# A change to a kernel

A Trainium2 kernel in raw Bass for eight cores. Each change is traced through the code before it is run; then its result is given, and at the end why.

## The inputs

The reference program's inputs, by name, type and shape, before any split over the cores:

~~~text
L0_attn_hidden_states: float32 [2, 1024, 256]
L0_attn_Wq: float32 [256, 256]
L0_attn_Wk: float32 [256, 64]
L0_attn_Wv: float32 [256, 64]
L0_attn_Wo: float32 [256, 256]
L0_ffn_w1: float32 [704, 256]
L0_ffn_w2: float32 [704, 256]
L0_ffn_w3: float32 [256, 704]
L1_attn_wq: float32 [2048, 256]
L1_attn_wk: float32 [512, 256]
L1_attn_wv: float32 [512, 256]
L1_attn_wo: float32 [256, 2048]
L1_ffn_w1: float32 [1024, 256]
L1_ffn_b1: float32 [1024]
L1_ffn_w2: float32 [256, 1024]
L1_ffn_b2: float32 [256]
~~~

## The kernel

This version passes the check below. Parts that the changes do not touch are left out, as marked.

~~~python
from contextlib import ExitStack
import numpy as np
import concourse.bass as bass
from concourse import mybir
F32 = mybir.dt.float32
F16 = mybir.dt.float16
U32 = mybir.dt.uint32
ALU = mybir.AluOpType
ACT = mybir.ActivationFunctionType
AX = mybir.AxisListType
CORES = 8
P = 128
B, S, DM = 2, 1024, 256
CPR = CORES // B
OWN = S // CPR
WIN = 32
SO = WIN + OWN
ROWS = (P, P, WIN)
COL0 = (WIN, WIN + P, 0)
NT = len(ROWS)
ORDER = (0, 2, 1)
NOWN = OWN // P
GROUPS = ((0, WIN + P), (WIN + P, SO))
GTILES = ((0, 2), (1,))
NG = len(GROUPS)
GN = GROUPS[0][1]
NK = S // P
KC = DM // P
EPS = 1e-5
BANK = 512
H0, KV0, D0 = 16, 4, 16
G0 = H0 // KV0
HD0 = H0 + KV0
QKV0 = (H0 + 2 * KV0) * D0
QD = 32
GQC = [G0 * (b - a) for a, b in GROUPS]
MT = [(g, j, i) for g in range(NG) for j in range(KV0) for i in range(GQC[g] // P)]
NH = GQC[0] // P
GJ = [(g, j) for g in range(NG) for j in range(KV0)]
NST = len(GJ) * NK
QTILES = -(-SO // P)
TW = 4 * D0
F0 = 704
FC0 = [P] * (F0 // P) + [F0 % P]
NF0 = len(FC0)
H1, KV1, D1 = 32, 8, 64
G1 = H1 // KV1
QB = 32
NQB = P // QB
LQ = NQB * G1 * QB
NM = NQB * G1
GP1 = KV1 // 2
NU = NOWN * GP1
NR = KV1 * D1
F1 = 1024
NF1 = F1 // P
U_PIECES = 8
MASKED = -60000.0
PROJ = [(0, None), (2, None)] + [(0, u) for u in range(GP1)] + [(1, None)] + [(1, GP1 + u) for u in range(GP1)]
NPJ = len(PROJ)
def build(nc, x_in, cos0, sin0, cos1, sin1, ident, pick, mask, wqkv0, wo0, w1, w2, w3,
          wq1, wk1, wv1, wo1, f1w1, f1b1, f1w2, f1b2, out):
    ctx = ExitStack()
    with ctx:
        def sb(name, shape, dt=F32):
            return ctx.enter_context(nc.sbuf_tensor(name, shape, dt))
        def sem(name):
            return ctx.enter_context(nc.semaphore(name))
        psum = ctx.enter_context(nc.psum_tensor("psum", [P, 8, BANK], F32))
        def bank(i):
            return psum[:, i, :]
        def bank16(i):
            return psum[:, i, :].bitcast(F16)
        def shared(name, words):
            area = sb(name, [P, words])
            def part():
                at = [0]
                def cut(cols, dt=F32):
                    n = cols if dt == F32 else cols // 2
                    a = area[:, at[0]:at[0] + n]
                    at[0] += n
                    assert at[0] <= words, (name, at[0], words)
                    return a if dt == F32 else a.bitcast(dt)
                return cut
            return part
        id32 = sb("id32", [P, P])
        id16 = sb("id16", [P, P], F16)
# ... lines 88 to 93 left out
        wqkv0_s = sb("wqkv0_s", [P, KC, QKV0])
        wo0_s = sb("wo0_s", [P, KV0, DM])
        wq1_s = sb("wq1_s", [P, KC, H1 * D1])
        wk1_s = sb("wk1_s", [P, KC, NR])
# ... lines 98 to 110 left out
        NLN = NK + 2 * NT + NOWN
# ... lines 112 to 130 left out
        NFR = 4
# ... lines 132 to 134 left out
        cut = area1()
        QTf = cut(H0 * SO, F16)
        QT = [QTf[:, H0 * a:H0 * b].rearrange("p (h s) -> p h s", h=H0) for a, b in GROUPS]
        KT = cut(KV0 * S, F16).rearrange("p (h s) -> p h s", h=KV0)
        V0 = cut(NK * KV0 * QD).rearrange("p (t g d) -> p t g d", t=NK, g=KV0)
        PR = 4
        prob0 = cut(PR * G0 * GN).rearrange("p (r n) -> p r n", r=PR)
        cut = area1()
        sT = cut(2 * LQ).rearrange("p (r n) -> p r n", r=2)
        sE = cut(2 * LQ).rearrange("p (r n) -> p r n", r=2)
        PT = cut(2 * LQ).rearrange("p (r n) -> p r n", r=2)
# ... lines 146 to 154 left out
        QR = 3
        qk32 = cut(QR * HD0 * D0).rearrange("p (r h d) -> p r h d", r=QR, h=HD0)
        ropeA = cut(HD0 * 8).rearrange("p (h d) -> p h d", h=HD0)
        ropeB = cut(HD0 * 8).rearrange("p (h d) -> p h d", h=HD0)
        T16 = cut(QR * HD0 * TW, F16).rearrange("p (r h d) -> p r h d", r=QR, h=HD0)
        cut = area3()
        hid = cut(NFR * GN).rearrange("p (r n) -> p r n", r=NFR)
        hlo = cut(8 * SO, F16).rearrange("p (f n) -> p f n", f=8)
        on = sb("on", [P, KV0, SO])
        mneg = sb("mneg", [P, len(MT) + 2 * NH], F16)
        warm = sb("warm", [P, BANK], F16)
        vals = sb("vals", [P, NT, NR])
        less16 = sb("less16", [P, 2 * KC * F1 // U_PIECES], F16)
# ... lines 168 to 179 left out
        xk_loaded = [sem(f"xk_loaded{i}") for i in range(4)]
        ident_loaded = sem("ident_loaded")
        loaded = sem("loaded")
# ... lines 183 to 185 left out
        wo0_zeroed = sem("wo0_zeroed")
# ... lines 187 to 198 left out
        q_zeroed = sem("q_zeroed")
        k_filled = sem("k_filled")
        prep = sem("prep")
# ... lines 202 to 205 left out
        rstd_ready = sem("rstd_ready")
# ... lines 207 to 221 left out
        half_ready = sem("half_ready")
# ... lines 223 to 277 left out
        MM = pe.matmul
        LN_ORDER = [(0, t) for t in range(NK)] + [(1, 0), (1, 2), (2, 0), (2, 2), (1, 1), (2, 1), (3, 0), (3, 1)]
        def ln_index(use, t):
            return LN_ORDER.index((use, t))
        def ln_stats(e, use, t):
            i = ln_index(use, t)
            rows = P if use == 0 else ROWS[t]
            src = xk[:, t, :] if use == 0 else x[0:rows, t, :]
            dve.bn_stats(stats[0:rows, i, :], src).then_inc(stat_done, 1)
            e.wait_ge(stat_done, i + 1)
            dve.bn_aggr(mv[0:rows, i, :], stats[0:rows, i, :]).then_inc(var_ready, 1)
        def ln_pow(e, use, t, n=1):
            i = ln_index(use, t)
            rows = P if use == 0 else ROWS[t]
            r = rstd[0:rows, i:i + n]
            e.wait_ge(var_ready, i + n)
            pool.tensor_scalar(r, mv[0:rows, i:i + n, 1], EPS, None, ALU.add).then_inc(eps_added, n)
            e.wait_ge(eps_added, i + n)
            pool.tensor_tensor(r, r, mhalf[0:rows, 0:n], ALU.pow).then_inc(rstd_ready, n)
        def ln_norm(e, use, t):
            i = ln_index(use, t)
            rows = P if use == 0 else ROWS[t]
            e.wait_ge(rstd_ready, i + 1)
            if use >= 2:
                e.wait_ge(xn_moved, ln_index(use - 1, t) + 1)
            src, dst = (xk[:, t, :], xkn[:, t, :]) if use == 0 else (x[0:rows, t, :], xn[0:rows, t, :])
            dve.tensor_scalar(dst, src, mv[0:rows, i, 0:1], rstd[0:rows, i:i + 1], ALU.subtract, ALU.mult).then_inc(xn_ready, 1)
        def ln_turn(e, use, t, dst):
            rows = P if use == 0 else ROWS[t]
            src = xkn[:, t, :] if use == 0 else xn[0:rows, t, :]
            e.wait_ge(xn_ready, ln_index(use, t) + 1)
            for k in range(KC):
                last = pe.transpose(dst[:, k, :], src[:, k * P:(k + 1) * P], id32[0:rows, 0:rows])
            last.then_inc(xn_moved, 1)
        THR_STEPS = 5
        SB = KV0 * NK
        EARLY_SLOTS = (
            "half half half half half max max row max max max max row max max max out max max row max max max out "
            "max max row max max max max out row max max max ").split()
        LATE_SLOTS = (
            "row out max max max out max row max max max out max row out out ").split()
        SINGLE = {("row", 0): 6, ("row", 5): 4, ("out", 3): 0, ("out", 4): 4, ("row", 6): 3, ("out", 5): 3, ("row", 7): 0,
# ... lines 320 to 332 left out
        def max_tiles(r):
            return [m for m in range(len(MT)) if MT[m][0:2] == GJ[r]]
        nth = [[s[0] for s in slots[:n + 1]].count(kind) for n, (kind, _, _) in enumerate(slots)]
        def emptied(n):
            kind = slots[n][0]
            signal = {"half": half_done, "max": max_done, "row": mrow_moved, "out": o_done}[kind]
            return signal, nth[n] + (NH if kind == "half" else 0)
        def last_use(b, before):
            return max(n for n in range(before) if slots[n][2] == b)
        def half_bank(i):
            return 7 if i % 2 else 5
        def query_pieces(u):
            for g, (a, b) in enumerate(GROUPS):
                lo, hi = max(a, u * P), min(b, (u + 1) * P)
                if lo < hi:
                    yield g, lo - a, hi - a, lo - u * P
        def exp_count(step, part=0):
            return 2 * step + part if step < SB else 2 * SB + step - SB
        def score_bank(step, part=0):
            return 4 + (2 * step + part) % 3 if step < SB else 5 + (step - SB) % 2
        def group_size(step):
            a, b = GROUPS[GJ[step // NK][0]]
            return b - a
        WO_BANK = {0: 2, 2: 3, 1: 4}
        TURN_BANK = (3, 5)
        UP_BANKS = ((4, 2), (6, 7))
        DOWN_BANK = {0: 3, 2: 4, 1: 7}
        def up_index(layer, g, f):
            return NF0 * g + f if layer == 0 else 2 * NF0 + NF1 * g + f
        def columns(layer, g):
            return GROUPS[g] if layer == 0 else (COL0[g], COL0[g] + P)
        def split_high(e, layer, g):
            a, b = columns(layer, g)
            src = bank(TURN_BANK[g] if layer == 0 else 2)[:, 0:KC * (b - a)].rearrange("p (k s) -> p k s", k=KC)
            e.wait_ge(xn_moved, ln_index(1, GTILES[g][-1]) + 1 if layer == 0 else ln_index(3, g) + 1)
            act.copy(xhi[:, :, a:b], src).then_inc(hi2_done, 1)
        def split_low(e, layer, g):
            a, b = columns(layer, g)
            src = bank(TURN_BANK[g] if layer == 0 else 2)[:, 0:KC * (b - a)].rearrange("p (k s) -> p k s", k=KC)
            e.wait_ge(hi2_done, 2 * layer + g + 1)
            dve.tensor_tensor(xlo[:, :, a:b], src, xhi[:, :, a:b], ALU.subtract).then_inc(lo2_done, 1)
# ... lines 374 to 387 left out
        def up1_bank(g, f):
            return UP1_BANKS[(NF1 * g + f) % len(UP1_BANKS)]
        def minus_max(e, engine, u):
            e.wait_ge(mb_done, u + 1)
            if u >= 2:
                e.wait_ge(pT_done, u - 1)
            engine.tensor_tensor(sE[:, u % 2, :].rearrange("p (m c) -> p m c", c=QB),
                                 sT[:, u % 2, :].rearrange("p (m c) -> p m c", c=QB),
                                 mboth[:, u % 2, :].unsqueeze(2).to_broadcast([P, NM, QB]), ALU.subtract).then_inc(sub_done, 1)
        def normalise(e, engine, u):
            e.wait_ge(rc_done, u + 1)
            v = sE[:, u % 2, :].rearrange("p (m c) -> p m c", c=QB)
            engine.tensor_tensor(v, v, sboth[:, u % 2, :].unsqueeze(2).to_broadcast([P, NM, QB]), ALU.mult).then_inc(nrm_done, 1)
        V_ORDER = (0, 2, 1)
        VP = tuple((q, part, ev) for q in range(NQB) for part in range(2) for ev in range(2))
        def value_moves(i):
            t = V_ORDER[i]
            first = NQB * t if t < NOWN else -1
            return [(q, part, ev, first + q + part) for q, part, ev in VP
                    if q < ROWS[t] // QB and 0 <= first + q + part < NOWN * NQB]
        V_MOVES = [16 * len(value_moves(i)) for i in range(NT)]
        RAW_W = [wk1_s[:]] + [wq1_s[:, :, g * NR:(g + 1) * NR] for g in range(GP1)]
        RAW_W.insert(2, wv1_s[:])
        V_PIECE = 2
        def weight_piece(u):
            g = None if u is None else u % GP1
            return 0 if g is None else (1 if g == 0 else g + 2)
        def weight_halves(n):
            if n == 0:
                return halves0[:, :, 0, :], halves0[:, :, 1, :]
            both = RAW_W[n - 1].bitcast(F16)
            return both[:, :, 0:NR], both[:, :, NR:2 * NR]
        def weight_high(e, n):
            if n == 0:
                e.wait_ge(l1_loaded, 16 * 6)
            else:
                e.wait_ge(wl_done, n)
            act.copy(weight_halves(n)[0], RAW_W[n]).then_inc(wh_done, 1)
        def weight_low(e, n):
            e.wait_ge(wh_done, n + 1)
            high, low = weight_halves(n)
            pool.tensor_tensor(low, RAW_W[n], high, ALU.subtract).then_inc(wl_done, 1)
        @block.sync
        def _(e):
            def loads(signal, *pairs):
                for dst, src in pairs:
                    e.dma_start(dst, src).then_inc(signal, 16)
            for i in range(4):
                loads(xk_loaded[i], (xk[:, 2 * i:2 * i + 2, :],
                                     x_in[2 * i * P:2 * (i + 1) * P, :].rearrange("(t p) d -> p t d", p=P)))
            loads(rawt_loaded,
                  (raw1.rearrange("p (k f) -> p k f", k=KC), w1.rearrange("(k p) f -> p k f", p=P)),
                  (raw2.rearrange("p (k f) -> p k f", k=KC), w2.rearrange("(k p) f -> p k f", p=P)),
                  (raw3.rearrange("p (k f) -> p k f", f=DM)[:, 0:5, :], w3[0:640, :].rearrange("(k p) f -> p k f", p=P)),
                  (raw3[0:64, 5 * DM:], w3[640:704, :]))
            loads(rawu_loaded,
                  (raw4.rearrange("p (k f) -> p k f", k=KC), f1w1.rearrange("(k p) f -> p k f", p=P)),
                  (raw5.rearrange("p (k f) -> p k f", f=DM), f1w2.rearrange("(k p) f -> p k f", p=P)))
            loads(x_loaded, (pick_s[:], pick), (x[:, 0:NOWN, :], x_in[WIN:SO, :].rearrange("(t p) d -> p t d", p=P)),
                  (x[0:WIN, NOWN, :], x_in[0:WIN, :]))
            e.wait_ge(wo0_zeroed, 1)
            for h in range(G0):
                loads(wo0_loaded, (wo0_s[QD * h:QD * h + D0, :, :],
                                   wo0.rearrange("(j h d) f -> h d j f", h=G0, d=D0)[h]))
            loads(l1_loaded,
                  (mask16[:].rearrange("p a n -> p (a n)"), mask),
                  (c1[:].rearrange("p t c -> p (t c)"), cos1),
                  (s1[:].rearrange("p t a c -> p (t a c)"), sin1),
                  (wk1_s[:], wk1.rearrange("(k p) f -> p k f", p=P)),
                  (wq1_s[:], wq1.rearrange("(k p) f -> p k f", p=P)),
                  (wv1_s[:], wv1.rearrange("(k p) f -> p k f", p=P)))
            loads(wo1_loaded,
                  (wo1_s[:], wo1.rearrange("(k p) f -> p k f", p=P)),
                  (b1c[:], f1b1),
                  (b2r[:], f1b2.rearrange("(a n) -> a n", a=1).to_broadcast([P, DM])))
            for i in range(NT):
                e.wait_ge(vp_moved, i + 1)
                if i == 0:
                    e.wait_ge(vb_zeroed, 1)
                for q, part, ev, b in value_moves(i):
                    quad = QB * (2 * part + ev)
                    loads(vb_placed[i], (Vb[quad:quad + QB, b, :, ev * D1:(ev + 1) * D1],
                                         vals[QB * q:QB * q + QB, i, :].rearrange("p (g e d) -> p g e d", e=2, d=D1)[:, :, ev, :]))
            for t in range(NOWN):
                e.wait_ge(xd_res, t + 1)
                e.dma_start(out[t * P:(t + 1) * P, :], x[:, t, :]).then_inc(x_stored, 16)
            e.wait_ge(x_stored, 16 * NOWN)
        @block.tensor
        def _(e):
            def queries(m):
                g, j, i = MT[m]
                return QT[g][:, G0 * j:G0 * j + G0, :].rearrange("p h s -> p (h s)")[:, i * P:(i + 1) * P]
            def half(m, second, b):
                MM(bank(b), queries(m), KT[:, MT[m][1], second * BANK:(second + 1) * BANK], start=True, stop=True).then_inc(half_ready, 1)
            e.wait_ge(warm_zeroed, 1)
            def keep_warm(n, b):
                for _ in range(n):
                    MM(bank(b), warm[:, 0:P], warm[:], start=True, stop=True)
            keep_warm(14, 7)
            e.wait_ge(ident_loaded, 16)
            def turn_keys(t):
                if t >= 2:
                    e.wait_ge(xT_ready, t - 1)
                ln_turn(e, 0, t, bank(t % 2)[:, 0:KC * P].rearrange("p (k s) -> p k s", k=KC))
            def qkv0(u):
                e.wait_ge(xT_ready, u + 1)
                if u >= 2:
                    e.wait_ge(rope_mul, u - 1)
                    e.wait_ge(v0_out, u - 1)
                if u == 0:
                    e.wait_ge(loaded, 16 * 3)
                first = 0 if u < QTILES else H0 * D0
                for k in range(KC):
                    last = MM(bank(2 + u % 2)[:, first:QKV0], xkT[:, k, u * P:(u + 1) * P], wqkv0_s[:, k, first:],
                              start=(k == 0), stop=(k == KC - 1))
                last.then_inc(qkv_ready, 1)
            def turn_qk(u):
                if u == 0:
                    e.wait_ge(id16_done, 1)
                e.wait_ge(lo_done, u + 1)
                groups = ((4, 0, 8, qa_ready, qa_moved), (5, 8, 16, qb_ready, qb_moved), (6, 16, 20, kT_ready, kT_moved))
                for o, h0, h1, ready, moved in groups[0 if u < QTILES else 2:]:
                    rows = min(P, SO - u * P) if o < 6 else P
                    if u >= 1:
                        e.wait_ge(moved, u)
                    for h in range(h0, h1):
                        last = pe.transpose(bank16(o)[0:TW, (h - h0) * P:(h - h0) * P + rows],
                                            T16[0:rows, u % QR, h, :], id16[0:rows, 0:rows])
                    last.then_inc(ready, 1)
            def first_half(i):
                if i == 0:
                    e.wait_ge(q_zeroed, 1)
                    e.wait_ge(k_filled, 2)
                    e.wait_ge(qa_moved, QTILES)
                    e.wait_ge(qb_moved, QTILES)
                    e.wait_ge(kT_moved, NK // 2)
                if i >= 2:
                    e.wait_ge(half_done, i - 1)
                half(i, 0, half_bank(i))
            def slot(n):
                kind, which, b = slots[n]
                before = [] if kind == "row" and which == 0 else [m for m in range(n) if slots[m][2] == b or (b == 1 and slots[m][0:3:2] == ("max", 0))]
                if before:
                    signal, value = emptied(before[-1])
                    e.wait_ge(signal, value)
                if (kind, which) == ("row", 5):
                    e.wait_ge(exp_done, exp_count(SB))
                if (kind, which) in (("row", 6), ("out", 5)):
                    e.wait_ge(lo2_done, 1)
                if n == 0:
                    e.wait_ge(kT_moved, NK)
                    e.wait_ge(rope_mul, NK)
                    e.wait_ge(v0_out, NK)
                if kind == "half":
                    half(which, 1, b)
                elif kind == "max":
                    kv = MT[which][1]
                    for part in range(2):
                        last = MM(bank(b + part), queries(which), KT[:, kv, part * BANK:(part + 1) * BANK], start=True, stop=True)
                    last.then_inc(max_ready, 1)
                elif kind == "row":
                    if which == 0:
                        e.wait_ge(comb_done, 1)
                    else:
                        e.wait_ge(max_done, max_tiles(which)[-1] + 1 - NH)
                    dst = psum[TW:TW + 1, b, :].bitcast(F16)
                    for i, m in enumerate(max_tiles(which)):
                        last = MM(dst[:, i * P:(i + 1) * P], mneg[:, m:m + 1], id16[:],
                                  start=True, stop=True, is_transpose=True, tile_position=(0, TW))
                    last.then_inc(mrow_ready, 1)
                else:
                    n = group_size(NK * which)
                    if which == 0:
                        e.wait_ge(x_loaded, 16 * 3)
                    e.wait_ge(osum_done, which + 1)
                    MM(bank(b)[:, 0:n], pick_s[:], osum[:, 0:n], start=True, stop=True).then_inc(den_ready, 1)
            def scores0(step, part):
                r, kt = divmod(step, NK)
                g, j = GJ[r]
                if kt == 0 and part == 0:
                    e.wait_ge(mrow_moved, r + 1)
                used = [exp_count(n, i) for n in range(max(0, step - 2), step) for i in range(2 if n < SB else 1)
                        if score_bank(n, i) == score_bank(step, part)]
                if used:
                    e.wait_ge(exp_done, used[-1] + 1)
                first, heads = (G0 * j + 2 * part, 2) if g == 0 else (G0 * j, G0)
                q = QT[g][:, first:first + heads, :].rearrange("p h s -> p (h s)")
                MM(bank(score_bank(step, part))[:, 0:heads * group_size(step)], KT[:, j, kt * P:(kt + 1) * P], q,
                   start=True, stop=True).then_inc(st_ready, 1)
            def products(step):
                r, kt = divmod(step, NK)
                n = group_size(step)
                if kt == 0 and r >= 1:
                    e.wait_ge(osum_done, r)
                e.wait_ge(exp_done, exp_count(step + 1))
                for h in range(G0):
                    last = MM(psum[QD * h:QD * h + QD, 7, 0:n], V0[:, kt, GJ[r][1], :], prob0[:, step % PR, h * n:(h + 1) * n],
                              start=(kt == 0), stop=(kt == NK - 1), tile_position=(0, QD * h))
                last.then_inc(pv_done, 1)
            def out0(t, j):
                last = MM(bank(WO_BANK[t])[0:ROWS[t], 0:DM], on[:, j, COL0[t]:COL0[t] + ROWS[t]], wo0_s[:, j, :],
                          start=(j == 0), stop=(j == KV0 - 1))
                if j == KV0 - 1:
                    last.then_inc(wo_ready, 1)
            def turn0(g):
                a, b = GROUPS[g]
                dst = bank(TURN_BANK[g])[:, 0:KC * (b - a)].rearrange("p (k s) -> p k s", k=KC)
                for t in GTILES[g]:
                    ln_turn(e, 1, t, dst[:, :, COL0[t] - a:COL0[t] - a + ROWS[t]])
            def up0(g, f):
# ... lines 598 to 607 left out
                for i, w in enumerate((t1, t2)):
                    for k in range(KC):
                        for part, xs in enumerate((xhi, xlo)):
                            last = MM(o[:, i, 0:b - a], w[:, k, f * P:f * P + size], xs[:, k, a:b],
                                      start=(k == 0 and part == 0), stop=(k == KC - 1 and part == 1))
                last.then_inc(up_ready, 1)
            def down0(t):
                g = 1 if t == 1 else 0
                if t == 0:
                    e.wait_ge(o_done, KV0 + 2)
                else:
                    e.wait_ge(hid_done, NF0 * (g + 1))
                for f, size in enumerate(FC0):
                    e.wait_ge(hlo_done, up_index(0, g, f) + 1)
                    for part, hs in enumerate((hhi, hlo)):
                        last = MM(bank(DOWN_BANK[t])[0:ROWS[t], 0:DM], hs[0:size, f, COL0[t]:COL0[t] + ROWS[t]], t3[0:size, f, :],
                                  start=(f == 0 and part == 0), stop=(f == NF0 - 1 and part == 1))
                last.then_inc(down_ready, 1)
            def turn_x(t):
                if t != ORDER[0]:
                    e.wait_ge(xo_moved, ORDER.index(t))
                if t == 1:
                    e.wait_ge(vp_moved, 2)
                ln_turn(e, 2, t, bank(2)[:, 0:KC * ROWS[t]].rearrange("p (k s) -> p k s", k=KC))
            def halves_product(o, t, piece):
                rows, cols = ROWS[t], slice(COL0[t], COL0[t] + ROWS[t])
                e.wait_ge(wl_done, piece + 1)
                high, low = weight_halves(piece)
                terms = [(xs, k, w) for k in range(KC) for xs, w in ((xqhi, high), (xqhi, low), (xqlo, high))]
                for i, (xs, k, w) in enumerate(terms):
                    last = MM(o[0:rows, :], xs[:, k, cols], w[:, k, :], start=(i == 0), stop=(i == len(terms) - 1))
                return last
            def project(n):
                t, u = PROJ[n]
                e.wait_ge(xo_moved, ORDER.index(t) + 1)
                if n < 2:
                    signal, value = emptied(last_use(n, len(slots)))
                    e.wait_ge(signal, value)
                else:
                    e.wait_ge(pj_read, n - 1)
                halves_product(bank(n % 2), t, weight_piece(u)).then_inc(pj_ready, 1)
            def attend(step):
                if step < 0:
                    e.wait_ge(prep, 2)
                    scores0(0, 0)
                    scores0(0, 1)
                else:
                    if step + 1 < NST:
                        scores0(step + 1, 0)
                    if step >= 1:
                        products(step - 1)
                    if step + 1 < SB:
                        scores0(step + 1, 1)
            def out0_early(g):
                if g == 0:
                    e.wait_ge(wo0_loaded, 16 * G0)
                    signal, value = emptied(last_use(2, len(slots)))
                    e.wait_ge(signal, value)
                else:
                    e.wait_ge(xb_res, 2)
                e.wait_ge(o_done, KV0 * (g + 1) - 1)
                for j in range(KV0 - 1):
                    for t in GTILES[g]:
                        out0(t, j)
            def out0_last(g):
                e.wait_ge(o_done, KV0 * (g + 1))
                for t in GTILES[g]:
                    out0(t, KV0 - 1)
            def turn_heads(n):
                rows = ROWS[PROJ[n][0]]
                if n >= 1:
                    e.wait_ge(tr_moved, n)
                e.wait_ge(pj_rot, n + 1)
                for c in range(4):
                    last = pe.transpose(bank(3)[:, c * P:c * P + rows], rot[0:rows, n % 2, c * P:(c + 1) * P], id32[0:rows, 0:rows])
                last.then_inc(tr_ready, 1)
            def values(i):
                t = V_ORDER[i]
                if i >= 1:
                    e.wait_ge(vp_moved, i)
                else:
                    e.wait_ge(xo_moved, 2)
                if t == 1:
                    e.wait_ge(xo_moved, NT)
                halves_product(bank(2), t, V_PIECE).then_inc(vp_ready, 1)
            def scores(u):
# ... lines 694 to 702 left out
                o = 4 + u % 2
                MM(bank(o)[:, 0:LQ], id16[:], mask16[:, 1 if s == 0 else 0, :], start=True, stop=False, skip_group_check=True)
                for q in range(NQB):
                    for part in range(2):
                        k0 = (NQB * s + q + 1 - part) * QB
                        for ev in range(2):
                            quad = 32 * (2 * part + ev)
                            rows = slice(ev * D1, (ev + 1) * D1)
                            last = MM(psum[quad:quad + 32, o, q * P:(q + 1) * P], KT1[rows, gp, k0:k0 + QB],
                                      QT1[rows, u % 2, :, q * QB:(q + 1) * QB],
                                      start=False, stop=True, tile_position=(ev * D1, quad), skip_group_check=True)
# ... lines 714 to 730 left out
            def out1(u):
                s, gp = u // GP1, u % GP1
                e.wait_ge(pv1_moved, u + 1)
                if u == 0:
                    e.wait_ge(wo1_loaded, 16 * 3)
                    e.wait_ge(xb_res, NT)
                if u == GP1:
                    e.wait_ge(xc_res, 1)
                for h in range(G1):
                    last = MM(bank(7)[:, s * DM:(s + 1) * DM], OT1[:, u % 2, h, :], wo1_s[:, G1 * gp + h, :],
                              start=(gp == 0 and h == 0), stop=(gp == GP1 - 1 and h == G1 - 1))
                last.then_inc(op_done, 1)
            def turn1(t):
                if t:
                    e.wait_ge(lo2_done, 2 + t)
                ln_turn(e, 3, t, bank(2)[:, 0:KC * P].rearrange("p (k s) -> p k s", k=KC))
# ... lines 747 to 762 left out
            def down1(t):
                a, b = columns(1, t)
                e.wait_ge(sT_done, NU)
                for f in range(NF1):
                    e.wait_ge(hlo_done, up_index(1, t, f) + 1)
                    for part, hs in enumerate((hhi, hlo)):
                        last = MM(bank(4 + t)[:, 0:DM], hs[:, f, a:b], u2[:, f, :],
                                  start=(f == 0 and part == 0), stop=(f == NF1 - 1 and part == 1))
                last.then_inc(down_ready, 1)
# ... lines 772 to 957 left out
        def _(e):
            e.dma_start(id32[:], ident).then_inc(ident_loaded, 16)
            for dst, src in ((wqkv0_s[:], wqkv0.rearrange("(k p) f -> p k f", p=P)),
                             (c0[:].rearrange("p t c -> p (t c)"), cos0), (s0[:].rearrange("p t c -> p (t c)"), sin0)):
                e.dma_start(dst, src).then_inc(loaded, 16)
            sums = ((P, raw1), (P, raw2), (P, raw3[:, 0:5 * DM]), (64, raw3[0:64, 5 * DM:]), (P, raw4), (P, raw5))
            def weight_sum(n):
                rows, raw = sums[n]
                e.wait_ge(rawt_loaded if n < 4 else rawu_loaded, 64 if n < 4 else 32)
                if n == 0:
                    e.wait_ge(wzero, 1)
                else:
                    e.wait_ge(absdone, n)
                sizes = work16[0:rows, 0:raw.shape[1]] if n < 4 else (u1, u2)[n - 4][:].rearrange("p k f -> p (k f)")
                act.activation(sizes, raw, ACT.Abs, accum_out=wabs[0:rows, n:n + 1]).then_inc(absdone, 1)
            def move_keys(t):
                e.wait_ge(xn_moved, t + 1)
                act.copy(xkT[:, :, t * P:(t + 1) * P],
                         bank(t % 2)[:, 0:KC * P].rearrange("p (k s) -> p k s", k=KC)).then_inc(xT_ready, 1)
            def move_qkv(u):
                e.wait_ge(qkv_ready, u + 1)
                if u >= QR:
                    e.wait_ge(lo_done, u - QR + 1)
                ps = bank(2 + u % 2)
                h0 = 0 if u < QTILES else H0
                act.copy(qk32[:, u % QR, h0:, 8:16],
                         ps[:, h0 * D0:HD0 * D0].rearrange("p (h d) -> p h d", d=D0)[:, :, 8:16])
                act.copy(V0[:, u, :, 0:D0],
                         ps[:, HD0 * D0:QKV0].rearrange("p (h d) -> p h d", d=D0)).then_inc(v0_out, 1)
# ... lines 987 to 999 left out
            def move_qb(u):
                e.wait_ge(qb_ready, u + 1)
                for g, a, b, r in query_pieces(u):
                    last = act.copy(QT[g][0:TW, 8:16, a:b],
                                    bank16(5)[0:TW, :].rearrange("p (h s) -> p h s", h=8)[:, :, r:r + b - a])
                last.then_inc(qb_moved, 1)
            def row(r):
                g, j = GJ[r]
                b = [s[2] for s in slots if s[0:2] == ("row", r)][0]
                e.wait_ge(mrow_ready, r + 1)
                src = psum[TW:TW + 1, b, :].bitcast(F16)[:, 0:GQC[g]]
                act.copy(QT[g][TW:TW + 1, G0 * j:G0 * j + G0, :], src.rearrange("p (h s) -> p h s", h=G0)).then_inc(mrow_moved, 1)
            def output_sums(r):
                n = group_size(NK * r)
                e.wait_ge(pv_done, (r + 1) * NK)
                if r >= 1:
                    e.wait_ge(o_done, r)
                act.copy(osum[:, 0:n], bank(7)[:, 0:n]).then_inc(osum_done, 1)
            def exps0(step):
                g = GJ[step // NK][0]
                n = (2 if g == 0 else G0) * group_size(step)
                for part in range(2 - g):
                    e.wait_ge(st_ready, exp_count(step, part) + 1)
                    if step >= PR:
                        e.wait_ge(pv_done, step - PR + 1)
                    act.activation(prob0[:, step % PR, part * n:(part + 1) * n], bank(score_bank(step, part))[:, 0:n], ACT.Exp,
                                   scale=float(D0) ** -0.5).then_inc(exp_done, 1)
            def gates(g, f):
                n, size = up_index(0, g, f), FC0[f]
                a, b = GROUPS[g]
                e.wait_ge(up_ready, n + 1)
                if n >= NFR:
                    e.wait_ge(hid_done, n - NFR + 1)
                act.activation(gate[0:size, n % NFR, 0:b - a], bank(UP_BANKS[g][f % 2])[0:size, 0:b - a], ACT.Tanh, scale=0.5
                               ).then_inc(gate_done, 1)
            def move_x(t):
                e.wait_ge(xn_moved, ln_index(2, t) + 1)
                act.copy(xqhi[:, :, COL0[t]:COL0[t] + ROWS[t]],
                         bank(2)[:, 0:KC * ROWS[t]].rearrange("p (k s) -> p k s", k=KC)).then_inc(xh_done, 1)
            def move_heads(n):
                t, u = PROJ[n]
                rows = ROWS[t]
                e.wait_ge(tr_ready, n + 1)
                src = bank(3).rearrange("p (c s) -> p c s", c=4)[:, :, 0:rows]
                if u is None:
                    act.copy(KT1[:, :, COL0[t]:COL0[t] + rows], src).then_inc(tr_moved, 1)
                else:
                    if u >= 2:
                        e.wait_ge(sc_ready, u - 1)
                    act.copy(QT1[:, u % 2, :, :], src).then_inc(tr_moved, 1)
            def move_values(i):
                rows = ROWS[V_ORDER[i]]
                e.wait_ge(vp_ready, i + 1)
                act.copy(vals[0:rows, i, :], bank(2)[0:rows, :]).then_inc(vp_moved, 1)
            def exps(u):
                e.wait_ge(sub_done, u + 1)
                act.activation(sE[:, u % 2, :], sE[:, u % 2, :], ACT.Exp, scale=float(D1) ** -0.5).then_inc(ex_done, 1)
            def move_outputs(u):
                e.wait_ge(pv1_ready, u + 1)
                if u >= 2:
                    e.wait_ge(op_done, u - 1)
                act.copy(OT1[:, u % 2, :, :], bank(6).rearrange("p (h s) -> p h s", h=G1)).then_inc(pv1_moved, 1)
            def gelus(t, f):
                n = up_index(1, t, f)
                e.wait_ge(up_ready, n + 1)
                if n >= NFR:
                    e.wait_ge(hlo_done, n - NFR + 1)
                act.activation(hid[:, n % NFR, 0:P], bank(up1_bank(t, f))[:, 0:P], ACT.Gelu, bias=b1c[:, f:f + 1]).then_inc(gate_done, 1)
# ... lines 1068 to 1197 left out
            for n in range(2):
                move_outputs(n + 6)
                gelus(0, n)
            for n in range(2, 8):
                gelus(0, n)
            split_high(e, 1, 1)
            for n in range(8):
                gelus(1, n)
        @block.vector
        def _(e):
            def half_max(i, second, b):
                e.wait_ge(half_ready, NH * second + i + 1)
                with nc.allow_low_precision(reason="a stabiliser: the same rounded value is in numerator and denominator"):
                    at = len(MT) + NH * second + i
                    dve.tensor_reduce(mneg[:, at:at + 1], bank(b), AX.X, ALU.max, negate=True).then_inc(half_done, 1)
            dve.memset(QTf[TW:P, :].bitcast(U32), 0).then_inc(q_zeroed, 1)
            def key_stats(t):
                e.wait_ge(xk_loaded[t // 2], 16)
                ln_stats(e, 0, t)
            def rope0(u):
                if u == 0:
                    e.wait_ge(loaded, 16 * 3)
                e.wait_ge(v0_out, u + 1)
                if u >= QR:
                    e.wait_ge(hi_done, u - QR + 1)
                    e.wait_ge(lo_done, u - QR + 1)
                if u >= 1:
                    e.wait_ge(rope_done, u)
                h0 = 0 if u < QTILES else H0
                nh = HD0 - h0
                qk = bank(2 + u % 2)[:, h0 * D0:HD0 * D0].rearrange("p (h d) -> p h d", d=D0)[:, :, 0:8]
# ... lines 1229 to 1238 left out
            def move_qa(u):
                e.wait_ge(qa_ready, u + 1)
                for g, a, b, r in query_pieces(u):
                    last = dve.tensor_copy(QT[g][0:TW, 0:8, a:b],
                                           bank16(4)[0:TW, :].rearrange("p (h s) -> p h s", h=8)[:, :, r:r + b - a])
                last.then_inc(qa_moved, 1)
            def move_k(u):
                e.wait_ge(kT_ready, u + 1)
                dve.tensor_copy(KT[0:TW, :, u * P:(u + 1) * P],
                                bank16(6)[0:TW, 0:4 * P].rearrange("p (h s) -> p h s", h=4)).then_inc(kT_moved, 1)
            def first_half_max(i):
                half_max(i, 0, half_bank(i))
            def empty(n):
                kind, which, b = slots[n]
                if kind == "half":
                    half_max(which, 1, b)
                    if which == NH - 1:
                        e.wait_ge(half_done, 2 * NH)
                        first = len(MT)
                        dve.tensor_tensor(mneg[:, 0:NH], mneg[:, first:first + NH], mneg[:, first + NH:first + 2 * NH],
                                          ALU.min).then_inc(comb_done, 1)
                elif kind == "max":
                    e.wait_ge(max_ready, nth[n])
                    with nc.allow_low_precision(reason="a stabiliser: the same rounded value is in numerator and denominator"):
                        dve.tensor_reduce(mneg[:, which:which + 1], psum[:, b:b + 2, :], AX.XY, ALU.max,
                                          negate=True).then_inc(max_done, 1)
                elif kind == "out":
                    g, j = GJ[which]
                    first, end = GROUPS[g]
                    e.wait_ge(den_ready, which + 1)
                    if which >= 1:
                        e.wait_ge(o_done, which)
                    dve.reciprocal(orec[:, 0:end - first], bank(b)[:, 0:end - first]).then_inc(orec_done, 1)
                    e.wait_ge(orec_done, which + 1)
                    dve.tensor_tensor(on[:, j, first:end], osum[:, 0:end - first], orec[:, 0:end - first], ALU.mult).then_inc(o_done, 1)
            def residual(use, t, src, done):
                dve.tensor_tensor(x[0:ROWS[t], t, :], src, x[0:ROWS[t], t, :], ALU.add).then_inc(done, 1)
            def hidden(g, f):
                n, size = up_index(0, g, f), FC0[f]
                a, b = GROUPS[g]
                e.wait_ge(gate_done, n + 1)
                if n >= NFR:
                    e.wait_ge(hlo_done, n - NFR + 1)
                dve.scalar_tensor_tensor(hid[0:size, n % NFR, 0:b - a], gate[0:size, n % NFR, 0:b - a], 1.0,
                                         bank(UP_BANKS[g][f % 2])[0:size, GN:GN + b - a], ALU.add, ALU.mult).then_inc(hid_done, 1)
            def after_down0(i):
                t = ORDER[i]
                e.wait_ge(down_ready, i + 1)
                rows = x[0:ROWS[t], t, :]
                dve.scalar_tensor_tensor(rows, bank(DOWN_BANK[t])[0:ROWS[t], 0:DM], 0.5, rows, ALU.mult, ALU.add).then_inc(xb_res, 1)
                e.wait_ge(xb_res, i + 1)
                ln_stats(e, 2, t)
            def after_out0(t):
                e.wait_ge(wo_ready, ORDER.index(t) + 1)
                if t == ORDER[0]:
                    e.wait_ge(x_loaded, 16 * 3)
                residual(1, t, bank(WO_BANK[t])[0:ROWS[t], 0:DM], xa_res)
                e.wait_ge(xa_res, ORDER.index(t) + 1)
                ln_stats(e, 1, t)
# ... lines 1298 to 1314 left out
            def move_low(t):
                e.wait_ge(xh_done, ORDER.index(t) + 1)
                cols = slice(COL0[t], COL0[t] + ROWS[t])
                dve.tensor_tensor(xqlo[:, :, cols], bank(2)[:, 0:KC * ROWS[t]].rearrange("p (k s) -> p k s", k=KC),
                                  xqhi[:, :, cols], ALU.subtract).then_inc(xo_moved, 1)
            def both_parts(dst, src, u, op, done):
                own, before = src[0:64, u % 2, :], src[64:P, u % 2, :]
                dve.tensor_tensor(dst[0:64, u % 2, :], own, before, op)
                dve.tensor_tensor(dst[64:P, u % 2, :], own, before, op).then_inc(done, 1)
            def turn_max(u):
                e.wait_ge(sc_ready, u + 1)
                if u >= 2:
                    e.wait_ge(sub_done, u - 1)
                dve.transpose(sT[:, u % 2, :], bank(4 + u % 2)[:, 0:LQ]).then_inc(sT_done, 1)
                e.wait_ge(sT_done, u + 1)
                dve.tensor_reduce(smax[:, u % 2, :], sT[:, u % 2, :].rearrange("p (m c) -> p m c", c=QB), AX.X, ALU.max
                                  ).then_inc(mx_done, 1)
                e.wait_ge(mx_done, u + 1)
                both_parts(mboth, smax, u, ALU.max, mb_done)
            def denominators(u):
                e.wait_ge(ex_done, u + 1)
                if u >= 2:
                    e.wait_ge(nrm_done, u - 1)
                dve.tensor_reduce(ssum[:, u % 2, :], sE[:, u % 2, :].rearrange("p (m c) -> p m c", c=QB), AX.X, ALU.add
                                  ).then_inc(sm_done, 1)
                e.wait_ge(sm_done, u + 1)
                both_parts(sboth, ssum, u, ALU.add, sb_done)
                e.wait_ge(sb_done, u + 1)
                dve.reciprocal(sboth[:, u % 2, :], sboth[:, u % 2, :]).then_inc(rc_done, 1)
            def turn_back(u):
                e.wait_ge(nrm_done, u + 1)
                if u >= 2:
                    e.wait_ge(pv1_ready, u - 1)
                dve.transpose(PT[:, u % 2, :], sE[:, u % 2, :]).then_inc(pT_done, 1)
            def after_out1(t):
                e.wait_ge(op_done, GP1 * (t + 1))
                residual(3, t, bank(7)[:, t * DM:(t + 1) * DM], xc_res)
                e.wait_ge(xc_res, t + 1)
                ln_stats(e, 3, t)
            def ternary(n):
                w, part = divmod(n, U_PIECES // 2)
                cols = slice(part * 2 * KC * F1 // U_PIECES, (part + 1) * 2 * KC * F1 // U_PIECES)
                raw = (raw4, raw5)[w][:, cols]
                if n == 0:
                    e.wait_ge(thr_step, 2 * THR_STEPS)
                else:
                    e.wait_ge(u_done, n)
                dve.tensor_scalar(less16[:], raw, thr[:, 1, 3 + w:4 + w], None, ALU.is_le).then_inc(less_done, 1)
                e.wait_ge(less_done, n + 1)
                dve.scalar_tensor_tensor((u1, u2)[w][:].rearrange("p k f -> p (k f)")[:, cols], raw, thr[:, 0, 3 + w:4 + w],
                                         less16[:], ALU.is_ge, ALU.subtract).then_inc(u_done, 1)
            def after_down1(t):
                e.wait_ge(down_ready, NT + t + 1)
                e.wait_ge(b2_done, t + 1)
                residual(4, t, bank(4 + t)[:, 0:DM], xd_res)
# ... lines 1370 to 1507 left out
            ln_norm(e, 3, 1)
            for n in range(5, 8):
                split_hidden(e, 1, 0, n)
            split_low(e, 1, 1)
            for n in range(8):
                split_hidden(e, 1, 1, n)
            after_down1(0)
            after_down1(1)
        @block.gpsimd
        def _(e):
            pool.memset(mhalf[:], -0.5)
            pool.memset(warm[:].bitcast(U32), 0).then_inc(warm_zeroed, 1)
            pool.memset(wabs[:], 0.0).then_inc(wzero, 1)
            pool.memset(V0[:, :, :, D0 + 1:QD], 0.0).then_inc(prep, 1)
            pool.memset(V0[:, :, :, D0:D0 + 1], 1.0).then_inc(prep, 1)
            e.wait_ge(prep, 2)
            pool.memset(KT[TW:P, :, :].bitcast(U32), 0).then_inc(k_filled, 1)
            e.wait_ge(k_filled, 1)
            ln_pow(e, 0, 0, 2)
            ln_pow(e, 0, 2, 2)
            e.wait_ge(rstd_ready, 4)
            pool.memset(KT[TW:TW + 1, :, :].bitcast(U32), 0x3C003C00).then_inc(k_filled, 1)
            e.wait_ge(k_filled, 2)
            ln_pow(e, 0, 4, 2)
            e.wait_ge(ident_loaded, 16)
            pool.tensor_copy(id16[:], id32[:]).then_inc(id16_done, 1)
            ln_pow(e, 0, 6, 2)
            pool.memset(wo0_s[:], 0.0).then_inc(wo0_zeroed, 1)
            def qk_low(u):
                e.wait_ge(hi_done, u + 1)
                if u < QTILES:
                    q16 = T16[:, u % QR, 0:H0, :].rearrange("p h (r d) -> p h r d", r=4)
                    pool.tensor_tensor(q16[:, :, 1:4:2, :], qk32[:, u % QR, 0:H0, :].unsqueeze(2).to_broadcast([P, H0, 2, D0]),
                                       q16[:, :, 0:4:2, :], ALU.subtract)
                k16 = T16[:, u % QR, H0:HD0, :].rearrange("p h (r d) -> p h r d", r=4)
                pool.tensor_tensor(k16[:, :, 2:4, :], qk32[:, u % QR, H0:HD0, :].unsqueeze(2).to_broadcast([P, KV0, 2, D0]),
                                   k16[:, :, 0:2, :], ALU.subtract).then_inc(lo_done, 1)
            def thresholds(w):
                a, b = ((0, 3), (3, 5))[w]
                s0, s1 = ((0, 4), (4, 6))[w]
                e.wait_ge(absdone, s1)
                first = THR_STEPS * w
                pool.partition_all_reduce(wtot[:, s0:s1], wabs[:, s0:s1], P, bass.bass_isa.ReduceOp.add).then_inc(thr_step, 1)
                e.wait_ge(thr_step, first + 1)
                if w == 0:
                    pool.tensor_tensor(wtot[:, 2:3], wtot[:, 2:3], wtot[:, 3:4], ALU.add).then_inc(thr_step, 1)
                    e.wait_ge(thr_step, first + 2)
                    pool.tensor_scalar(thr[:, 2, 0:3], wtot[:, 0:3], 1.0 / (DM * F0), 1e-8, ALU.mult, ALU.add).then_inc(thr_step, 1)
                    e.wait_ge(thr_step, first + 3)
                    pool.tensor_scalar(thr[:, 0, 0:3], thr[:, 2, 0:3], 0.5, None, ALU.mult).then_inc(thr_step, 1)
                else:
                    pool.tensor_scalar(thr[:, 0, 3:5], wtot[:, 4:6], 1.0 / (DM * F1), 0.7, ALU.mult, ALU.mult).then_inc(thr_step, 3)
                e.wait_ge(thr_step, first + 4)
                pool.tensor_scalar(thr[:, 1, a:b], thr[:, 0, a:b], -1.0, None, ALU.mult).then_inc(thr_step, 1)
                e.wait_ge(thr_step, first + THR_STEPS)
            flat = "p k f -> p (k f)"
            pieces = ((0, P, raw1, t1[:].rearrange(flat)), (1, P, raw2, t2[:].rearrange(flat)),
                      (2, P, raw3[:, 0:5 * DM], t3[:, 0:5, :].rearrange(flat)), (2, 64, raw3[0:64, 5 * DM:], t3[0:64, 5, :]))
            def ternary(n):
                i, rows, raw, q = pieces[n]
                less = work16[0:rows, 0:raw.shape[1]]
                if n:
                    e.wait_ge(qstep, 3 * n)
                pool.tensor_scalar(q, raw, thr[0:rows, 0, i:i + 1], None, ALU.is_gt).then_inc(qstep, 1)
                e.wait_ge(qstep, 3 * n + 1)
                pool.tensor_scalar(less, raw, thr[0:rows, 1, i:i + 1], None, ALU.is_lt).then_inc(qstep, 1)
                e.wait_ge(qstep, 3 * n + 2)
                pool.tensor_tensor(q, q, less, ALU.subtract).then_inc(qstep, 1)
            def zero_values():
                e.wait_ge(qkv_ready, NK)
                pool.memset(Vb, 0.0).then_inc(vb_zeroed, 1)
            def rotate(n):
                rows = ROWS[PROJ[n][0]]
                e.wait_ge(pj_read, n + 1)
                if n >= 2:
                    e.wait_ge(tr_ready, n - 1)
                pool.tensor_tensor(rot[0:rows, n % 2, :], rA[0:rows, n % 2, :], rB[0:rows, n % 2, :], ALU.add).then_inc(pj_rot, 1)
            def add_bias(t):
                e.wait_ge(wo1_loaded, 16 * 3)
                e.wait_ge(xn_ready, ln_index(3, t) + 1)
                pool.tensor_tensor(x[:, t, :], x[:, t, :], b2r[:], ALU.add).then_inc(b2_done, 1)
# ... lines 1589 to 1640 left out
def tables(chunk):
# ... lines 1642 to 1650 left out
    def tiles(table):
        t = np.zeros((P, NT, table.shape[1]), np.float32)
        for i in range(NT):
            t[0:ROWS[i], i] = table[COL0[i]:COL0[i] + ROWS[i]]
        return t.reshape(P, -1)
    def packed(table):
        return np.ascontiguousarray(table.reshape(NK, P, -1).transpose(1, 0, 2).reshape(P, -1))
    key, query = np.arange(QB)[:, None], np.arange(QB)[None, :]
    own = np.where(key <= query, 0.0, MASKED)
    before = np.where(key >= query, 0.0, MASKED)
    mask = np.zeros((2, 2, QB, 2, NQB, G1, QB), np.float16)
    for part, block in enumerate((own, before)):
# ... lines 1663 to 1665 left out
    pick = np.zeros((P, P), np.float32)
    for h in range(G0):
        pick[QD * h + D0, QD * h:QD * (h + 1)] = 1.0
    return {"cos0": packed(cos0), "sin0": packed(sin0), "cos1": tiles(cos1), "sin1": tiles(sin1),
            "ident": np.eye(P, dtype=np.float32), "pick": pick, "mask": mask.reshape(P, 2 * LQ)}
def kernel(**inputs):
# ... lines 1672 to 1684 left out
    cores = []
# ... lines 1686 to 1690 left out
    args = [nc.dram_tensor(k, v.shape, mybir.dt.from_np(v.dtype), kind="ExternalInput").ap() for k, v in cores[0].items()]
    out = nc.dram_tensor("out_0", (OWN, DM), F32, kind="ExternalOutput").ap()
# ... lines 1693 to 1696 left out
~~~

## The check

Each version is built for the chip and then run in the instruction-level simulator with its race detector on. The run must end, and the outputs must be finite and agree with the reference within bounds. A version can fail by a data race, a semaphore race, a deadlock, NaN or inf, wrong values, a read of memory that it has not written, or a refusal by the build. The simulator fills memory that was never written with NaN and refuses most reads of bytes that still belong to an earlier tile. The race detector takes semaphore waits and drains, with what follows from them, as order. Queue order serves between TensorE's matmuls and transposes, except in the row-tile case below; on another engine it does not order a compute instruction's write after an earlier compute instruction's read, whatever the distance. It also counts as data races, when nothing orders them, two engines on one PSUM bank and 32-partition quadrant, reads included; two matmuls from different row tiles of one tiling mode into one bank and quadrant; and two Pool instructions in which different Q7 cores both read or both write the same 16 partitions, the cores being counted from each operand's start partition. A wait on an engine's compute instruction covers its earlier compute instructions. Most reads of SBUF or PSUM bytes last written under another tensor's name are refused, padding included.

## Change 1, to the kernel above

~~~diff
--- before.py
+++ after.py
@@ -40,6 +40,7 @@
 NST = len(GJ) * NK
 QTILES = -(-SO // P)
 TW = 4 * D0
+KQ = TW + 1
 F0 = 704
 FC0 = [P] * (F0 // P) + [F0 % P]
 NF0 = len(FC0)
@@ -435,6 +436,9 @@
             for i in range(4):
                 loads(xk_loaded[i], (xk[:, 2 * i:2 * i + 2, :],
                                      x_in[2 * i * P:2 * (i + 1) * P, :].rearrange("(t p) d -> p t d", p=P)))
+            for i in range(4):
+                e.wait_ge(xk_loaded[i], 16)
+            e.wait_ge(loaded, 16 * 3)
             loads(rawt_loaded,
                   (raw1.rearrange("p (k f) -> p k f", k=KC), w1.rearrange("(k p) f -> p k f", p=P)),
                   (raw2.rearrange("p (k f) -> p k f", k=KC), w2.rearrange("(k p) f -> p k f", p=P)),
@@ -476,9 +480,9 @@
         def _(e):
             def queries(m):
                 g, j, i = MT[m]
-                return QT[g][:, G0 * j:G0 * j + G0, :].rearrange("p h s -> p (h s)")[:, i * P:(i + 1) * P]
+                return QT[g][0:KQ, G0 * j:G0 * j + G0, :].rearrange("p h s -> p (h s)")[:, i * P:(i + 1) * P]
             def half(m, second, b):
-                MM(bank(b), queries(m), KT[:, MT[m][1], second * BANK:(second + 1) * BANK], start=True, stop=True).then_inc(half_ready, 1)
+                MM(bank(b), queries(m), KT[0:KQ, MT[m][1], second * BANK:(second + 1) * BANK], start=True, stop=True).then_inc(half_ready, 1)
             e.wait_ge(warm_zeroed, 1)
             def keep_warm(n, b):
                 for _ in range(n):
@@ -517,7 +521,7 @@
             def first_half(i):
                 if i == 0:
                     e.wait_ge(q_zeroed, 1)
-                    e.wait_ge(k_filled, 2)
+                    e.wait_ge(k_filled, 1)
                     e.wait_ge(qa_moved, QTILES)
                     e.wait_ge(qb_moved, QTILES)
                     e.wait_ge(kT_moved, NK // 2)
@@ -543,7 +547,7 @@
                 elif kind == "max":
                     kv = MT[which][1]
                     for part in range(2):
-                        last = MM(bank(b + part), queries(which), KT[:, kv, part * BANK:(part + 1) * BANK], start=True, stop=True)
+                        last = MM(bank(b + part), queries(which), KT[0:KQ, kv, part * BANK:(part + 1) * BANK], start=True, stop=True)
                     last.then_inc(max_ready, 1)
                 elif kind == "row":
                     if which == 0:
@@ -571,8 +575,8 @@
                 if used:
                     e.wait_ge(exp_done, used[-1] + 1)
                 first, heads = (G0 * j + 2 * part, 2) if g == 0 else (G0 * j, G0)
-                q = QT[g][:, first:first + heads, :].rearrange("p h s -> p (h s)")
-                MM(bank(score_bank(step, part))[:, 0:heads * group_size(step)], KT[:, j, kt * P:(kt + 1) * P], q,
+                q = QT[g][0:KQ, first:first + heads, :].rearrange("p h s -> p (h s)")
+                MM(bank(score_bank(step, part))[:, 0:heads * group_size(step)], KT[0:KQ, j, kt * P:(kt + 1) * P], q,
                    start=True, stop=True).then_inc(st_ready, 1)
             def products(step):
                 r, kt = divmod(step, NK)
@@ -1210,7 +1214,8 @@
                 with nc.allow_low_precision(reason="a stabiliser: the same rounded value is in numerator and denominator"):
                     at = len(MT) + NH * second + i
                     dve.tensor_reduce(mneg[:, at:at + 1], bank(b), AX.X, ALU.max, negate=True).then_inc(half_done, 1)
-            dve.memset(QTf[TW:P, :].bitcast(U32), 0).then_inc(q_zeroed, 1)
+            dve.memset(QTf[TW:KQ, :].bitcast(U32), 0).then_inc(q_zeroed, 1)
+            dve.memset(wo0_s[:], 0.0).then_inc(wo0_zeroed, 1)
             def key_stats(t):
                 e.wait_ge(xk_loaded[t // 2], 16)
                 ln_stats(e, 0, t)
@@ -1521,18 +1526,14 @@
             pool.memset(V0[:, :, :, D0 + 1:QD], 0.0).then_inc(prep, 1)
             pool.memset(V0[:, :, :, D0:D0 + 1], 1.0).then_inc(prep, 1)
             e.wait_ge(prep, 2)
-            pool.memset(KT[TW:P, :, :].bitcast(U32), 0).then_inc(k_filled, 1)
+            pool.memset(KT[TW:KQ, :, :].bitcast(U32), 0x3C003C00).then_inc(k_filled, 1)
             e.wait_ge(k_filled, 1)
             ln_pow(e, 0, 0, 2)
             ln_pow(e, 0, 2, 2)
-            e.wait_ge(rstd_ready, 4)
-            pool.memset(KT[TW:TW + 1, :, :].bitcast(U32), 0x3C003C00).then_inc(k_filled, 1)
-            e.wait_ge(k_filled, 2)
             ln_pow(e, 0, 4, 2)
             e.wait_ge(ident_loaded, 16)
             pool.tensor_copy(id16[:], id32[:]).then_inc(id16_done, 1)
             ln_pow(e, 0, 6, 2)
-            pool.memset(wo0_s[:], 0.0).then_inc(wo0_zeroed, 1)
             def qk_low(u):
                 e.wait_ge(hi_done, u + 1)
                 if u < QTILES:
~~~

### Trace

1. The diff, hunk by hunk.
 - `KQ = TW + 1`: 64 + 1 = 65.
 - Sync block: after the four `xk` loads it adds waits on `xk_loaded[0..3]` at 16 and on `loaded` at 48, ahead of the `rawt_loaded` loads.
 - `queries` and `half`: the fp16 operands `QT[g]` and `KT` go from 128 partitions to `0:KQ`; banks 5 and 7 and the slot banks.
 - `first_half`: `k_filled` wait goes from 2 to 1.
 - `slot`, kind "max": `KT[0:KQ]`.
 - `scores0`: `QT[g][0:KQ]` and `KT[0:KQ]`; banks 4 to 6.
 - Vector block: the `QTf` memset covers `TW:KQ` only; a new `dve.memset(wo0_s[:], 0.0)` increments `wo0_zeroed`.
 - Gpsimd block: one memset of `KT[TW:KQ]` to 0x3C003C00 replaces a zero fill of 64..127 and a later fill of row 64; the waits on `rstd_ready` 4 and `k_filled` 2 go; the Pool memset of `wo0_s` goes.

2. Added Sync waits: can they block for ever? `xk_loaded[i]` gets 16 from the single DMA that the same queue issued just above, so each wait is reachable. `loaded` gets 16 from each of three DMAs (`wqkv0_s`, `c0`, `s0`), issued at the head of the `act` block after the `id32` load, with no wait in front of any of them. The total is 48 and the wait is 48. Only the full count is used, which is what the Trainium skill's DMA page requires: a completed DMA has contributed all 16. PE's `qkv0(0)` and `rope0(0)` already wait on the same 48. The scalar queue needs `rawt_loaded` only in `weight_sum`, later than its own DMA issues, so no cycle forms.

3. Do the later Sync loads still have their order? They wait for `wo0_zeroed` 1. Formerly that came from Pool after `ln_pow(e, 0, 6, 2)`; now it comes from the second instruction of the vector block, which has no wait before it. So Sync passes earlier. For `wo0_s` itself: DVE memset, increment, Sync wait, four loads of `wo0_s[QD * h:QD * h + D0, :, :]`, then `out0_early(0)` waits `wo0_loaded` 16*G0 = 64. The first writer is the memset over all 128 partitions, so rows 16..31 of each 32 are zero and rows 0..15 come from the DMA. The order write, write, read is closed by these semaphores.

4. The old wait also carried Pool's early work to Sync. Which loads could have leaned on it? After it, ahead of the next Sync wait, come `wo0_s`, `mask16`, `c1`, `s1`, `wk1_s`, `wq1_s`, `wv1_s`, `wo1_s`, `b1c`, `b2r`; the `Vb` placements behind them wait for `vp_moved` and `vb_zeroed`. Pool's early instructions touch `mhalf`, `warm`, `wabs`, `V0`, `KT`, `mv`, `rstd`, `id16`, `id32`. `V0`, `KT`, `mv`, `rstd` and `id16` serve well after that point, so a load could not have overlaid them in the passing version. `xk` is read by `ln_norm` after `rstd_ready`, for tiles 3 to 7 an access the old wait did not cover either. `wo0_s`, `wk1_s` and `wq1_s` are tensors of their own; the allocations of a few others are not printed. No printed pair of accesses loses its order.

5. Score operands on 65 partitions: are all used rows written? `KT` rows 0..63 come from `move_k` for u = 0..7, columns 128u to 128u+127. Row 64 comes from the Pool memset, all KV0*S = 4096 fp16 columns, each 0x3C00 = 1.0. `QT` rows 0..63 come from `move_qa` (heads 0..7) and `move_qb` (heads 8..15); row 64 comes from `dve.memset(QTf[TW:KQ, :]...)` over 16*288 = 4608 fp16 columns, that is 2304 words. Rows 65..127 are now never written through these views. All three printed kinds of matmul that read them (`half`, `max`, `scores0`) are cut to `0:KQ`, and the other QT/KT lines only write `0:TW` or `TW:TW+1`.

6. Are the values the same? Before, rows 65..127 held zeros in both operands, adding nothing. Row 64 gives QT row 64 times 1.0: zero during the max phase, then the negated maximum after `row(r)`. For r = 0, `row` transposes wait `comb_done`, and `act` waits `mrow_ready` before writing row 64; `scores0` waits `mrow_moved` r+1. For a middle r = 4 and the last r = 7 the transposes wait `max_done` at the last tile of that r, so the max reads precede the overwrite. The sums therefore match.

7. Is a contraction over 65 partitions legal? Both operands start at partition 0 with 65 rows; the output remains 128 partitions, start 0. Moving columns are at most 512 (`2 * 160 = 320` and `4 * 128 = 512` in `scores0`, 512 for keys in `half`). The row position is still the one at partition 0. More than 64 rows cannot sit in a 64-row tile, so no second row tile arises for the bank rule. The Trainium skill's TensorE page places tile starts at 32-partition steps but does not say that a row count must be a multiple of 32.

8. `k_filled`: could PE proceed before row 64 is filled? The only increment now is on the sole KT memset. `first_half(0)` waits for 1, which is that memset's completion, and later PE reads follow in PE's own stream. Pool also waits `k_filled` 1 before `ln_pow`. No printed wait for 2 remains; unprinted blocks could hold one, and that is not guessed at.

9. Q7 cores. A memset starting at partition 64 counts core 0 on partitions 64..79, while full-height instructions use core 4 there. Neighbours: before it, `V0` memsets, separated by `prep` 2, which also covers the earlier `mhalf`, `warm` and `wabs` writes. After it, `ln_pow(e, 0, 0, 2)`, separated by `k_filled` 1. The old second memset needed `rstd_ready` 4 in front and `k_filled` 2 behind for the same reason; with it gone, neither wait has anything left to separate.

10. The removed `rstd_ready` wait leaves `ln_pow(e, 0, 2, 2)` directly before `ln_pow(e, 0, 4, 2)`. Both start at partition 0; columns 2..3 and 4..5 of `rstd` are disjoint. `eps_added` runs 2, 4, 6, 8 and each add is awaited at i+2 before its pow. `rstd_ready` is raised by 2 per pow on one engine in order, as the pair for t = 0 and 2 already does. The `id16` copy starts at partition 0 too. No ordering is lost.

11. DVE neighbours: two memsets into different tensors (`QTf` row 64 and `wo0_s`), then statistics on `xk`. `QTf[TW:KQ]` starts at partition 64 as the old form did. `q_zeroed` is incremented by the first memset and PE waits for it; `act`'s later row 64 write follows through PE and `mrow_ready`. The new memset writes SBUF in fp32, legal for VectorE.

12. Overlay in the area of `QT` and `KT`: the second layout (`sT`, `sE`, `PT`) now lies over bytes whose rows 65..127 were not zeroed. `sT` is written by `dve.transpose` from a full bank, `sE` by `minus_max` over P, `PT` by `turn_back`, each over 128 partitions before its read. They share the area's name. The unprinted cuts cannot be checked.

13. Weighing: no fault follows from the printed lines. The riskiest new access is PE's read of `KT` row 64 after a single memset, closed by `k_filled` 1; next is the 65-row matmul, whose operands agree and are fully written. The residual doubt is unseen waits or overlays. The version is expected to pass.

Verdict before the run: it passes the check (chance of passing: 89 in 100).

### Result

The version passed the check. It also gave the right result on a Trainium2 chip.

## Why change 1 passed

A near version failed with a data race:

~~~text
RaceCondition: Serialization hazard (Pool instruction with Q7 core 4 writing SBUF partitions 64-79 then Pool instruction with Q7 core 0 writing SBUF partitions 64-79): the earlier instruction is Pool instruction #9 and engine Pool is only synchronized with Pool instructions through #4 when the current instruction issues; two Q7 cores both reading, or both writing, the same 16 SBUF partitions at the same time can corrupt data and hang the Pool engine (seen on trn2 hardware). Make the Pool engine wait for the earlier instruction's completion before it issues the current one.
Earlier instruction:
[cut]
~~~

From that version to this one:

~~~diff
--- before.py
+++ after.py
@@ -1526,5 +1526,7 @@
             pool.memset(V0[:, :, :, D0 + 1:QD], 0.0).then_inc(prep, 1)
             pool.memset(V0[:, :, :, D0:D0 + 1], 1.0).then_inc(prep, 1)
+            e.wait_ge(prep, 2)
             pool.memset(KT[TW:KQ, :, :].bitcast(U32), 0x3C003C00).then_inc(k_filled, 1)
+            e.wait_ge(k_filled, 1)
             ln_pow(e, 0, 0, 2)
             ln_pow(e, 0, 2, 2)
~~~

The change leaves one Pool memset that starts at partition 64, `pool.memset(KT[TW:KQ, :, :].bitcast(U32), 0x3C003C00)`. Q7 cores are counted from the operand's start partition, so there core 0 serves partitions 64-79, of which this memset writes only 64. In the memsets before it, such as `pool.memset(V0[:, :, :, D0:D0 + 1], 1.0)`, the operand starts at partition 0 and core 4 writes those partitions. Queue order does not hold the cores together, so a completion wait must stand between. `e.wait_ge(prep, 2)` is that wait, and its second count comes from the last `V0` memset.

The near version lacks it. Its message reports core 4 writing 64-79, then core 0 writing 64-79, with Pool synchronized only through #4. That order of cores fits a full-height memset followed by the `KT` memset; that #9 is a `V0` memset is likely, since the message names no buffer. The near version also lacks `e.wait_ge(k_filled, 1)`, which separates the `KT` memset from the full-height `rstd` writes of `ln_pow(e, 0, 0, 2)`. That opposite order, core 0 then core 4, is not what the message shows, and no run tests it alone. The rule comes from the message and the settled core map.

The trace in hindsight. The forecast was right. Step 9 decided it: it counted core 0 against core 4 on partitions 64..79 and named `prep` 2 in front of the memset and `k_filled` 1 behind it. Step 10 closed the removed `rstd_ready` wait, since its neighbours all start at partition 0. The pass settles, for this build and run, the 65-row contraction left open in step 7, and the unseen `k_filled` waits and unprinted overlays that steps 8 and 12 left open; step 4 also rested partly on allocations that are not printed. The chip gave the right result as well.

To carry over. When a Pool instruction's start partition differs from its neighbours', recount the Q7 cores from each operand's start and check for a completion wait on both sides wherever different cores both read or both write the same 16 partitions.
